# A change to a kernel

A Trainium2 kernel in raw Bass. Each change is traced through the code before it is run; then its result is given, and at the end why.

## The inputs

From the reference program:

~~~python
kernel_name = 'mk_perceiver_d1_seqx_r8_b33bd4'
~~~

The reference program's inputs, by name, type and shape:

~~~text
x: float32 [4, 128, 128]
ctx_1024: float32 [4, 2048, 128]
L0_xattn_w_q: float32 [128, 1024]
L0_xattn_w_k: float32 [128, 1024]
L0_xattn_w_v: float32 [128, 1024]
L0_xattn_w_o: float32 [1024, 128]
L0_attn_W_Q: float32 [8, 128, 16]
L0_attn_W_K: float32 [8, 128, 16]
L0_attn_W_V: float32 [8, 128, 16]
L0_attn_W_G: float32 [128, 128]
L0_attn_W_O: float32 [128, 128]
L0_attn_gn_weight: float32 [128]
L0_attn_gn_bias: float32 [128]
L0_ffn_q_nw: float32 [255, 128]
L0_ffn_q_nb: float32 [255]
L0_ffn_q_w1: float32 [256, 128, 16]
L0_ffn_q_b1: float32 [256, 16]
L0_ffn_q_w2: float32 [256, 16, 128]
L0_ffn_q_b2: float32 [256, 128]
L0_ffn_k_nw: float32 [255, 128]
L0_ffn_k_nb: float32 [255]
L0_ffn_k_w1: float32 [256, 128, 16]
L0_ffn_k_b1: float32 [256, 16]
L0_ffn_k_w2: float32 [256, 16, 128]
L0_ffn_k_b2: float32 [256, 128]
L0_ffn_v_nw: float32 [255, 128]
L0_ffn_v_nb: float32 [255]
L0_ffn_v_w1: float32 [256, 128, 16]
L0_ffn_v_b1: float32 [256, 16]
L0_ffn_v_w2: float32 [256, 16, 128]
L0_ffn_v_b2: float32 [256, 128]
L0_ffn_f_nw: float32 [255, 128]
L0_ffn_f_nb: float32 [255]
L0_ffn_f_w1: float32 [256, 128, 16]
L0_ffn_f_b1: float32 [256, 16]
L0_ffn_f_w2: float32 [256, 16, 128]
L0_ffn_f_b2: float32 [256, 128]
~~~

## The kernel

This version passes the check below. Parts that the changes do not touch are left out, as marked.

~~~python
import concourse.bass as bass
from concourse import mybir
from contextlib import ExitStack
F32 = mybir.dt.float32
F32R = mybir.dt.float32r
I32 = mybir.dt.int32
ALU = mybir.AluOpType
ACT = mybir.ActivationFunctionType
AXX = mybir.AxisListType.X
P = 128
D = 128
B = 4
NK = 2048
H, DH = 16, 64
HEADS = B * H
PAIRS = HEADS // 2
PPB = H // 2
KT = NK // P
CH = 4
KPC = KT // CH
RH, RE = 8, 16
LEAVES, NODES, DEPTH, LW = 256, 255, 8, 16
W1 = D * LW
UP_ROW = W1 + LW
DOWN_ROW = W1 + D
EPS = 1e-5
QSCALE = DH ** -0.5
FSCALE = D ** -0.5
PE_AT = dict(of="PE", proj=44, xn1_t=46, qk=47, vg=48, score0=49, score1=50, yv=51, gated_t=53.5, wo=54, xf_t=57,
             logits=58, logits_v=59, qk_t=70, att=71, attp_t=72, attv=73, y_t=74, logits_f=75)
ACT_AT = dict(of="ACT", xn1_t=47, qk=48, vg=49, gated_t=54, xf_t=58, down0=64, down1=66, down2=68, qk_t=71,
              att=72, attp_t=73, y_t=75, gelu=86, down3=88)
DVE_AT = dict(of="DVE", x1=45, silu=49, decay0=50, decay1=51, norm=52, x2=55, xl=56, turns=59, route=59,
              route_v=61, hid0=63, hid1=65, out0=66, hid2=67, out1=68, out2=70, attmax=72, y=74, turns_f=76,
              route_f=77, hid3=85, out3=90)
POOL_AT = dict(of="Pool", xn1=45, rope=48, mask_q=48, gate=52, xl=55, xf=56, cur=57, gather_up01=59,
               gather_down01=59, up0=61, up1=63, gather_up2=64, down0=65, gather_down2=66, up2=66, down1=67, down2=69, cur_f=72, gather3=77,
               up3=81, down3=89)
BEFORE_LAST_AT = {
    ("PE", "qk_t"): 81.5, ("PE", "att"): 82, ("PE", "attp_t"): 83, ("PE", "attv"): 84, ("PE", "y_t"): 85,
    ("PE", "logits_f"): 85.5,
    ("ACT", "down1"): 74, ("ACT", "down2"): 74, ("ACT", "qk_t"): 82, ("ACT", "att"): 83, ("ACT", "attp_t"): 84,
    ("ACT", "y_t"): 85, ("ACT", "gelu"): 95, ("ACT", "down3"): 96,
    ("DVE", "out0"): 71, ("DVE", "hid2"): 71, ("DVE", "out1"): 78, ("DVE", "out2"): 81,
    ("DVE", "attmax"): 83, ("DVE", "y"): 85, ("DVE", "turns_f"): 86, ("DVE", "route_f"): 86, ("DVE", "hid3"): 94,
    ("DVE", "out3"): 96,
    ("Pool", "gather_down2"): 66, ("Pool", "down1"): 70, ("Pool", "down2"): 74, ("Pool", "cur_f"): 76,
    ("Pool", "gather3"): 86, ("Pool", "up3"): 90, ("Pool", "down3"): 94,
}
LAST_AT = {
    ("ACT", "down0"): 66, ("ACT", "down1"): 68, ("ACT", "down2"): 70, ("DVE", "hid2"): 65,
    ("Pool", "gather_up2"): 60, ("Pool", "up1"): 62, ("Pool", "gather_down01"): 63, ("Pool", "gather_down2"): 63,
    ("Pool", "up2"): 63,
}
LAST = max(int(u) for t in (PE_AT, ACT_AT, DVE_AT, POOL_AT) for u in t.values() if u != t["of"])
SLOTS = H * (B - 1) + LAST // 2 + 1
def steps_at(table, slot, place):
    moved = {B - 2: BEFORE_LAST_AT, B - 1: LAST_AT}
    return [(k, b) for b in range(B) for k, u in table.items()
            if k != "of" and 2 * H * b + moved.get(b, {}).get((table["of"], k), u) == 2 * slot + place]
def shares(b, t):
    if b == B - 1:
        return (11, 10, 0, False) if t < 3 else (8, 5, 6, False)
    if b == B - 2 and t:
        return (10 if t == 2 else LW), 8, 0, False
    return LW, LW // 2, 0, True
def query_pair(slot):
    return (slot + 2) // 2 if slot % 2 == 0 and (slot + 2) // 2 < PAIRS else None
def ot_pair(slot):
    return (slot - 6) // 2 if slot % 2 == 0 and 0 <= (slot - 6) // 2 < PAIRS else None
def o_pair(slot):
    return (slot - 5) // 2 if slot % 2 and 0 <= (slot - 5) // 2 < PAIRS else None
def wqk_pair(slot):
    return (slot + 3) // 2 if slot % 2 and (slot + 3) // 2 < PPB else None
def ring_items(slot):
    out = [("T", slot - 2, g) for g in range(CH)] if 0 <= slot - 2 < HEADS else []
    if any(pair(slot) is not None for pair in (query_pair, ot_pair, o_pair, wqk_pair)):
        out.append(("X", slot, 0))
    return out
RING, BY_DVE, BY_ACT = {}, {}, {}
for _slot in range(SLOTS):
    for _item in ring_items(_slot):
        RING[_item] = len(RING)
        if _item[0] == "T" or query_pair(_slot) is not None:
            BY_DVE[_item] = len(BY_DVE) + 1
        if _item[0] == "X" and any(pair(_slot) is not None for pair in (ot_pair, o_pair, wqk_pair)):
            BY_ACT[_item] = len(BY_ACT) + 1
RING_ORDER = list(RING)
def program(nc, x, ctx_rows, ctx_t, wq_t, wk_t, w_v, w_o, w_small, xpos, decay, head_mask, gn_wb, node_w,
            node_b, up_rows, down_rows, leaf_ids, ident_in, out):
    es = ExitStack()
    with es:
        def sb(name, shape, dt=F32):
            return es.enter_context(nc.sbuf_tensor(name, shape, dt))
        def pb(name, shape):
            return es.enter_context(nc.psum_tensor(name, shape, F32))
        def sem(name):
            return es.enter_context(nc.semaphore(name))
# ... lines 99 to 104 left out
        q_hi, q_lo = sb("q_hi", [P, 2, 2 * P], F32R), sb("q_lo", [P, 2, 2 * P], F32R)
        wqk_room = sb("wqk_room", [P, UP_ROW])
        wqk = wqk_room[:, 0:H * D].rearrange("p (h d) -> p h d", h=H)
        wv = sb("wv", [P, H * DH])
        wo = sb("wo", [P, PPB, D])
        x_sb = sb("x_sb", [P, B, D])
        xn_t = sb("xn_t", [P, B, P])
        av_sb = sb("av_sb", [P, 2 * P])
        o_sb = sb("o_sb", [P, 2, DH])
        ot_sb = sb("ot_sb", [P, PPB, P])
        chunk_max = sb("chunk_max", [P, 2, 2])
        neg_max = sb("neg_max", [P, HEADS])
        sums = sb("sums", [P, HEADS, 2])
        sum_all = sb("sum_all", [P, HEADS])
        rsum = sb("rsum", [P, HEADS])
        ident = sb("ident", [P, P])
# ... lines 121 to 130 left out
        var = sb("var", [P, RH])
        rstd = sb("rstd", [P, RH])
        half = sb("half", [P, 2, RH])
        x1, x2, xf, y = sb("x1", [P, D]), sb("x2", [P, D]), sb("xf", [P, D]), sb("y", [P, D])
        xn1_sb, tr_sb = sb("xn1_sb", [P, D]), sb("tr_sb", [P, 2, P])
        qk_ab, qk_x = sb("qk_ab", [P, 4, P]), sb("qk_x", [P, 2, P])
        qk_a, qk_b = qk_ab[:, 0:2, :], qk_ab[:, 2:4, :]
        xl = qk_b[:, 0, :]
        v_sb, silu = sb("v_sb", [P, D]), sb("silu", [P, D])
# ... lines 140 to 143 left out
        gate = ysq
        right = sb("right", [P, 3, NODES], I32)
        cur = sb("cur", [P, 3, LEAVES // 2])
        idx = sb("idx", [P, 4], I32)
        leaf = [sb("leaf0", [P, UP_ROW])] + [sb(f"leaf{i}", [P, DOWN_ROW]) for i in (1, 2, 3)]
        prob_room = prob[:].rearrange("p a k -> p (a k)")
        wq_rows, wk_rows = (leaf[i][0:DH, 0:H * D].rearrange("p (h d) -> p h d", h=H) for i in (0, 1))
        def by_head(w):
            return w.rearrange("(h p) d -> p h d", p=DH)
        def by_key_tile(chunk):
            return chunk.rearrange("p (k d) -> p k d", d=D)
        def up_rows_at(b, t):
            return wqk_room[:] if (b, t) == (B - 1, 2) else leaf[(0, 1, 0, 2)[t]][:, 0:UP_ROW]
        def down_rows_at(b, t):
            return prob_room[:, 0:DOWN_ROW] if (b, t) == (B - 1, 2) else leaf[(2, 3, 1, 3)[t]][:]
# ... lines 159 to 165 left out
        ps_ring = pb("ps_ring", [P, 2, 512])
        ps_av = pb("ps_av", [P, 512])
        ps_m = pb("ps_m", [P, 512])
        ps_rest = [ps_m[:]] * (B - 1) + [ps_s[:, 0:512]]
        names = """
            ld_x ld_wqk ld_st0 ld_st1 ld_st2 ld_st3 ld_wvo ld_rest got_up0 got_up1 got_up2
            got_up3 got_down0 got_down1 got_down2 got_down3 ct_hi_ready c_hi_ready stored
            var_ready rstd_ready xn_ready xnt_done xnt_ready ld_wqk_rest wqk_done wqk_ready
            q0_done q0_ready ct_split c_split s_done negmax_ready exp_done ring_filled ring_free
            ring_taken hi_done av_done av_taken dve_link pool_link proj_done xn1_ready xn1t_done
            xn1t_ready gatedt_ready xft_ready qkt_ready apt_ready yt_ready qk_done qk_copied
            qkx_ready qmask_ready vg_done v_ready eg_ready silu_ready rsum_ready sc_done
            sm_ready y_done gated_ready gatedt_done wo_done xf_ready xft_done lg_done mask_ready
# ... lines 179 to 181 left out
        S = {n: sem(n) for n in names}
        block = es.enter_context(nc.Block())
        def part(pair, kt):
            return (0, kt) if kt < KT // 2 else (1 + pair % 2, kt - KT // 2)
        def h_done(b, t):
            return (S["h_ready"], 3 * b + t + 1) if t < 3 else (S["gelu_done"], b + 1)
        def variances(b, i):
            return 2 + 4 * b + i
        def store(sp, b):
            sp.wait_ge(S["out_ready"], b + 1)
            sp.dma_start(out[b], res[:]).then_inc(S["stored"], 16)
        @block.sync
        def _(sp):
            def load_ct(i):
                b, c = i // CH, i % CH
                if b:
                    sp.wait_ge(S["c_split"], CH * (b - 1) + c + 1)
                sp.dma_start(stage[:, c, :], ctx_t[b, :, 512 * c:512 * (c + 1)]).then_inc(S[f"ld_st{c}"], 16)
            def load_c(i):
                b, c = i // CH, i % CH
                sp.wait_ge(S["ct_split"], i + 1)
                rows = ctx_rows[b, 512 * c:512 * (c + 1), :]
                sp.dma_start(by_key_tile(stage[:, c, :]), rows.rearrange("(k p) d -> p k d", p=P))\
                    .then_inc(S[f"ld_st{c}"], 16)
            sp.dma_start(x_sb[:], x.rearrange("b p d -> p b d")).then_inc(S["ld_x"], 16)
            for c in range(CH):
                load_ct(c)
            sp.dma_start(wq_rows[:, 4:H, :], by_head(wq_t)[:, 4:H, :]).then_inc(S["ld_wqk_rest"], 16)
            sp.dma_start(wk_rows[:, 4:H, :], by_head(wk_t)[:, 4:H, :]).then_inc(S["ld_wqk_rest"], 16)
            sp.dma_start(wv[:], w_v).then_inc(S["ld_wvo"], 16)
            sp.dma_start(wo[:], w_o.rearrange("(i p) n -> p i n", p=P)).then_inc(S["ld_wvo"], 16)
            sp.dma_start(wsm[:], w_small).then_inc(S["ld_rest"], 16)
            sp.dma_start(xp[:], xpos).then_inc(S["ld_rest"], 16)
            sp.dma_start(dec[:], decay).then_inc(S["ld_rest"], 16)
            sp.dma_start(hmask[:], head_mask).then_inc(S["ld_rest"], 16)
            sp.dma_start(gn[:], gn_wb.partition_broadcast(P)).then_inc(S["ld_rest"], 16)
            sp.dma_start(nw[:], node_w).then_inc(S["ld_rest"], 16)
            sp.dma_start(nb[:], node_b.partition_broadcast(P)).then_inc(S["ld_rest"], 16)
            sp.dma_start(lid[:], leaf_ids.partition_broadcast(P)).then_inc(S["ld_rest"], 16)
            for c in range(CH):
                load_c(c)
            for b in range(B):
                if b + 1 < B:
                    for c in range(CH):
                        load_ct(CH * (b + 1) + c)
                    for c in range(CH):
                        load_c(CH * (b + 1) + c)
                if b >= 1:
                    store(sp, b - 1)
            store(sp, B - 1)
            sp.wait_ge(S["stored"], 16 * B)
        @block.tensor
        def _(pe):
            def mm(o, l, r, start=True, stop=True):
                return nc.tensor.matmul(o, l, r, start=start, stop=stop)
            def ring_slot(item):
                i = RING[item]
                if i >= 2:
                    before = RING_ORDER[i - 2]
                    if before in BY_DVE:
                        pe.wait_ge(S["ring_free"], BY_DVE[before])
                    if before in BY_ACT:
                        pe.wait_ge(S["ring_taken"], BY_ACT[before])
                return ps_ring[:, i % 2, :]
            def rest(k, b):
                m, tr, xn1 = ps_rest[b], transposed[b], normed[b]
                if k == "proj":
                    pe.wait_ge(S["ring_taken"], BY_ACT[("X", H * b + 2 * (PPB - 1) + 6, 0)])
                    if b == B - 1:
                        pe.wait_ge(S["exp_done"], 2 * HEADS)
                    elif b >= 1:
                        pe.wait_ge(S["maskf_ready"], b)
                    for i in range(PPB):
                        last = mm(m[:, 0:P], ot_sb[:, i, :], wo[:, i, :], i == 0, i == PPB - 1)
                    last.then_inc(S["proj_done"], 1)
                elif k == "xn1_t":
                    pe.wait_ge(S["xn1_ready"], b + 1)
                    nc.tensor.transpose(m[:, P:2 * P], xn1, ident[:]).then_inc(S["xn1t_done"], 1)
                elif k == "qk":
                    pe.wait_ge(S["xn1t_ready"], b + 1)
# ... lines 262 to 334 left out
            def transposes(n, g):
                pe.wait_ge(S["exp_done"], 2 * n + g // 2 + 1)
                o = ring_slot(("T", n, g))
                for i in range(KPC):
                    k = (KPC * g + i) * P
                    last = nc.tensor.transpose(o[:, i * P:(i + 1) * P], prob[:, n % 2, k:k + P], ident[:])
                last.then_inc(S["ring_filled"], 1)
            def context_half(pair, half_no):
                b = pair // PPB
                pe.wait_ge(S["ring_free"], BY_DVE[("T", 2 * pair + 1, 2 * half_no + 1)])
                if pair % PPB == 0:
                    pe.wait_ge(S["c_split"], CH * b + 2 * (half_no + 1))
                if half_no == 0 and pair >= 1:
                    pe.wait_ge(S["av_taken"], pair)
                for kt in range(8 * half_no, 8 * half_no + 8):
                    pp, row = part(pair, kt)
                    first, end = kt == 0, kt == KT - 1
                    mm(ps_av[:, 0:2 * P], c_hi[:, kt, :], pt_hi[:, pp, row, :], first, False)
                    mm(ps_av[:, 0:2 * P], c_hi[:, kt, :], pt_lo[:, pp, row, :], False, False)
                    last = mm(ps_av[:, 0:2 * P], c_lo[:, kt, :], pt_hi[:, pp, row, :], False, end)
                last.then_inc(S["av_done"], 1)
            def queries(pair, o):
                for j in range(2):
                    last = mm(o[:, j * P:(j + 1) * P], wqk[:, (2 * pair + j) % H, :], xn_t[:, pair // PPB, :])
                return last
            def wqk_products(pair, o):
                for j in range(2):
                    last = mm(o[:, j * D:(j + 1) * D], wq_rows[:, 2 * pair + j, :], wk_rows[:, 2 * pair + j, :])
                return last
            pe.wait_ge(S["ld_wqk"], 48)
            wqk_products(0, ps_av[:, 0:2 * D])
            wqk_products(1, ps_av[:, 2 * D:4 * D]).then_inc(S["wqk_done"], 1)
            pe.wait_ge(S["xn_ready"], 1)
            for t in range(B):
# ... lines 369 to 373 left out
            for s in range(SLOTS):
# ... lines 375 to 383 left out
                    transposes(tr, 3)
                for k, b in steps_at(PE_AT, s, 0):
                    rest(k, b)
                if s % 2 and 0 <= (s - 3) // 2 < PAIRS:
                    context_half((s - 3) // 2, 0)
                if s % 2 == 0 and 0 <= (s - 4) // 2 < PAIRS:
                    context_half((s - 4) // 2, 1)
                for k, b in steps_at(PE_AT, s, 1):
                    rest(k, b)
                if ("X", s, 0) in RING:
                    o = ring_slot(("X", s, 0))
                    if query_pair(s) is not None:
                        if 2 <= query_pair(s) < PPB:
                            pe.wait_ge(S["ring_taken"], BY_ACT[("X", s - 1, 0)])
                        last = queries(query_pair(s), o)
                    if wqk_pair(s) is not None:
                        pe.wait_ge(S["ld_wqk_rest"], 32)
                        last = wqk_products(wqk_pair(s), o[:, P:3 * P])
                    if ot_pair(s) is not None:
                        pe.wait_ge(S["ring_taken"], BY_ACT[("X", s - 1, 0)])
                        last = nc.tensor.transpose(o[:, 256:256 + P], o_sb[:].rearrange("p a b -> p (a b)"), ident[:])
                    if o_pair(s) is not None:
                        pair = o_pair(s)
                        if pair == 0:
                            pe.wait_ge(S["ld_wvo"], 32)
                        pe.wait_ge(S["av_taken"], pair + 1)
                        for j in range(2):
                            h = (2 * pair + j) % H
                            last = mm(o[:, DH * j:DH * (j + 1)], av_sb[:, j * P:(j + 1) * P],
                                      wv[:, DH * h:DH * (h + 1)])
                    last.then_inc(S["ring_filled"], 1)
                for k, b in steps_at(PE_AT, s, 1.5):
                    rest(k, b)
        @block.scalar
        def _(act):
            def rest(k, b):
                m, tr, xn1 = ps_rest[b], transposed[b], normed[b]
                if k == "xn1_t":
                    if b == B - 1:
                        act.wait_ge(S["c_split"], CH * B)
                    act.wait_ge(S["xn1t_done"], b + 1)
                    nc.scalar.copy(tr[:, 0, :], m[:, P:2 * P]).then_inc(S["xn1t_ready"], 1)
                elif k == "qk":
                    act.wait_ge(S["qk_done"], b + 1)
                    nc.scalar.copy(qk_ab[:].rearrange("p a b -> p (a b)"), m).then_inc(S["qk_copied"], 1)
                elif k == "vg":
                    act.wait_ge(S["vg_done"], b + 1)
                    act.wait_ge(S["qkx_ready"], b + 1)
                    nc.scalar.copy(v_sb[:], m[:, 0:P]).then_inc(S["v_ready"], 1)
                    nc.scalar.copy(gate, m[:, P:2 * P])
                    nc.scalar.activation(silu[:], m[:, P:2 * P], ACT.Exp, scale=-1.0).then_inc(S["eg_ready"], 1)
                elif k == "gated_t":
                    act.wait_ge(S["gatedt_done"], b + 1)
                    nc.scalar.copy(tr[:, 1, :], m[:, P:2 * P]).then_inc(S["gatedt_ready"], 1)
                elif k == "xf_t":
                    act.wait_ge(S["xft_done"], b + 1)
                    nc.scalar.copy(tr[:, 0, :], m[:, 0:P]).then_inc(S["xft_ready"], 1)
                elif k == "qk_t":
                    act.wait_ge(S["qkt_done"], b + 1)
                    nc.scalar.copy(tr.rearrange("p a b -> p (a b)"), m[:, 0:2 * P])\
                        .then_inc(S["qkt_ready"], 1)
                elif k == "att":
                    act.wait_ge(S["nm_ready"], b + 1)
                    nc.scalar.activation(xn1, m[:, 2 * P:3 * P], ACT.Exp, bias=att_nm[:], scale=FSCALE,
                                         accum_out=att_sum[:]).then_inc(S["ap_ready"], 1)
                elif k == "attp_t":
                    act.wait_ge(S["apt_done"], b + 1)
                    nc.scalar.copy(tr[:, 0, :], m[:, 3 * P:4 * P]).then_inc(S["apt_ready"], 1)
                elif k == "y_t":
                    act.wait_ge(S["yt_done"], b + 1)
                    nc.scalar.copy(tr[:, 1, :], m[:, P:2 * P]).then_inc(S["yt_ready"], 1)
                elif k == "gelu":
                    act.wait_ge(S["ff_pre"], b + 1)
                    nc.scalar.activation(hid[:, 3, :], hid[:, 3, :], ACT.Gelu).then_inc(S["gelu_done"], 1)
            def down_part(b, t, second):
                if not second:
                    act.wait_ge(*h_done(b, t))
                    act.wait_ge(S[f"got_down{t}"], 16 * (b + 1))
                w, n = down_rows_at(b, t), shares(b, t)[1]
                for l in range(n // 4, n) if second else range(n // 4):
                    last = nc.scalar.activation(w[:, D * l:D * (l + 1)], w[:, D * l:D * (l + 1)], ACT.Copy,
                                                scale=hid[:, t, l:l + 1])
                if second:
                    last.then_inc(S["weighed"], 1)
            def upper_ct(i):
                b, c = i // CH, i % CH
                act.wait_ge(S[f"ld_st{c}"], 16 * (2 * b + 1))
                if b:
                    act.wait_ge(S["s_done"], CH * (H * b - 1) + c + 1)
                nc.scalar.copy(ct_hi[:, 512 * c:512 * (c + 1)], stage[:, c, :]).then_inc(S["ct_hi_ready"], 1)
            def upper_c(i):
                b, c = i // CH, i % CH
                act.wait_ge(S[f"ld_st{c}"], 16 * (2 * b + 2))
                if b:
                    act.wait_ge(S["av_done"], 2 * PPB * b - 1 + c // 2)
                nc.scalar.copy(c_hi[:, KPC * c:KPC * (c + 1), :], by_key_tile(stage[:, c, :]))\
                    .then_inc(S["c_hi_ready"], 1)
            act.dma_start(wq_rows[:, 0:4, :], by_head(wq_t)[:, 0:4, :]).then_inc(S["ld_wqk"], 16)
            act.dma_start(wk_rows[:, 0:4, :], by_head(wk_t)[:, 0:4, :]).then_inc(S["ld_wqk"], 16)
            act.dma_start(ident[:], ident_in).then_inc(S["ld_wqk"], 16)
            def wqk_scaled(first, count, src):
                return nc.scalar.activation(wqk[:, first:first + count, :], src.rearrange("p (h d) -> p h d", d=D),
                                            ACT.Copy, scale=QSCALE)
            upper_ct(0)
            upper_ct(1)
            act.wait_ge(S["wqk_done"], 1)
            wqk_scaled(0, 4, ps_av[:]).then_inc(S["wqk_ready"], 1)
            act.wait_ge(S["xnt_done"], 1)
            nc.scalar.copy(xn_t[:].rearrange("p b t -> p (b t)"), ps_m[:]).then_inc(S["xnt_ready"], 1)
            act.wait_ge(S["q0_done"], 1)
            nc.scalar.copy(q_hi[:, 0, :], ps_m[:, 0:2 * P]).then_inc(S["hi_done"], 1)
            for c in range(2, CH):
                upper_ct(c)
            for s in range(SLOTS):
# ... lines 498 to 505 left out
                if s % H == 0 and 0 < s // H < B:
                    upper_ct(CH * (s // H) + 2)
                    upper_ct(CH * (s // H) + 3)
                if ("X", s - 1, 0) in RING:
                    i = RING[("X", s - 1, 0)]
                    act.wait_ge(S["ring_filled"], i + 1)
                    if ot_pair(s - 1) is not None:
                        nc.scalar.copy(ot_sb[:, ot_pair(s - 1) % PPB, :], ps_ring[:, i % 2, 256:256 + P])\
                            .then_inc(S["ring_taken"], 1)
                    if query_pair(s - 1) is not None:
                        nc.scalar.copy(q_hi[:, query_pair(s - 1) % 2, :], ps_ring[:, i % 2, 0:2 * P])\
                            .then_inc(S["hi_done"], 1)
                    if wqk_pair(s - 1) is not None:
                        last = wqk_scaled(2 * wqk_pair(s - 1), 2, ps_ring[:, i % 2, P:3 * P])
                        if o_pair(s - 1) is None:
                            last.then_inc(S["ring_taken"], 1)
                    if o_pair(s - 1) is not None:
                        pair = o_pair(s - 1)
                        act.wait_ge(S["rsum_ready"], pair + 1)
                        for j in range(2):
                            last = nc.scalar.activation(o_sb[:, j, :], ps_ring[:, i % 2, DH * j:DH * (j + 1)],
                                                        ACT.Copy, scale=rsum[:, 2 * pair + j:2 * pair + j + 1])
                        last.then_inc(S["ring_taken"], 1)
                taken = (s - 5) // 2
                if s % 2 and 0 <= taken < PAIRS:
                    act.wait_ge(S["av_done"], 2 * taken + 2)
                    nc.scalar.copy(av_sb[:], ps_av[:, 0:2 * P]).then_inc(S["av_taken"], 1)
                for g in range(CH):
                    for k, b in steps_at(ACT_AT, s, 0):
# ... lines 535 to 554 left out
                        upper_c(CH * entry + 2 + g)
                for k, b in steps_at(ACT_AT, s, 1):
                    rest(k, b)
        @block.vector
        def _(dve):
            links = [0]
            his = [0]
            def link(ins):
                links[0] += 1
                ins.then_inc(S["dve_link"], 1)
                dve.wait_ge(S["dve_link"], links[0])
            def tt(o, a, b_, op):
                return nc.vector.tensor_tensor(o, a, b_, op)
            def statistics(src, eps, scale=1.0):
                link(nc.vector.bn_stats(st6[:, 0, :], src))
                link(nc.vector.bn_aggr(mv[:, 0, :], st6[:, 0, :]))
                nc.vector.tensor_scalar(var[:, 0:1], mv[:, 0, 1:2], scale, eps, ALU.mult, ALU.add)\
                    .then_inc(S["var_ready"], 1)
            def route(first, count):
                mine = cur[:, first:first + count, :]
                for level in range(DEPTH - 1, -1, -1):
                    n = 1 << level
                    by_node = mine.rearrange("p t (n w) -> p t n w", n=n)
                    if level == DEPTH - 1:
                        take = lid[:, 1:2, :].to_broadcast([P, count, LEAVES // 2])
                    else:
                        take = by_node[:, :, :, LEAVES // 4 // n]
                    link(nc.vector.copy_predicated(by_node[:, :, :, 0],
                                                   right[:, first:first + count, n - 1:2 * n - 1], take))
# ... lines 584 to 600 left out
            def leaf_output(b, t):
# ... lines 602 to 613 left out
                link(nc.vector.reduce_sum(tree[:, t, :], by_channel, axis=AXX))
                tt(tree[:, t, :], tree[:, t, :], rows[:, W1:DOWN_ROW], ALU.add).then_inc(S["leaf_taken"], 1)
            def groups(ap):
                return ap.rearrange("p (h v) -> p h v", h=RH)
            def rest(k, b):
                m, tr, xn1 = ps_rest[b], transposed[b], normed[b]
                if k == "x1":
                    dve.wait_ge(S["proj_done"], b + 1)
                    link(tt(x1[:], m[:, 0:P], x_sb[:, b, :], ALU.add))
                    statistics(x1[:], EPS)
                elif k == "silu":
                    dve.wait_ge(S["eg_ready"], b + 1)
                    link(nc.vector.tensor_scalar_add(silu[:], silu[:], 1.0))
                    link(nc.vector.reciprocal(silu[:], silu[:]))
                    tt(silu[:], gate, silu[:], ALU.mult).then_inc(S["silu_ready"], 1)
                elif k in ("decay0", "decay1"):
                    second = int(k == "decay1")
# ... lines 631 to 643 left out
                        .then_inc(S["var_ready"], 1)
                elif k == "x2":
                    dve.wait_ge(S["wo_done"], b + 1)
                    link(tt(x2[:], m[:, 2 * P:3 * P], x1[:], ALU.add))
                    statistics(x2[:], EPS)
                elif k == "xl":
                    dve.wait_ge(S["xl_ready"], b + 1)
# ... lines 651 to 715 left out
            def lower(n, g):
                i = RING[("T", n, g)]
                his[0] += 1
                dve.wait_ge(S["hi_done"], his[0])
                pp, row = part(n // 2, KPC * g)
                at = (slice(None), pp, slice(row, row + KPC), slice(P * (n % 2), P * (n % 2 + 1)))
                tt(pt_lo[at], ps_ring[:, i % 2, :].rearrange("p (k q) -> p k q", k=KPC), pt_hi[at].bitcast(F32),
                   ALU.subtract).then_inc(S["ring_free"], 1)
            def max_half(n, e):
                dve.wait_ge(S["s_done"], CH * n + 2 * e + 2)
                links[0] += 1
                nc.vector.reduce_max(chunk_max[:, n % 2, e:e + 1], ps_s[:, 1024 * e:1024 * (e + 1)], axis=AXX)\
                    .then_inc(S["dve_link"], 1)
            for s in range(SLOTS):
                n, tr = s, s - 2
                if query_pair(s - 1) is not None:
                    i, j = RING[("X", s - 1, 0)], query_pair(s - 1) % 2
                    his[0] += 1
                    dve.wait_ge(S["hi_done"], his[0])
                    tt(q_lo[:, j, :], ps_ring[:, i % 2, 0:2 * P], q_hi[:, j, :].bitcast(F32), ALU.subtract)\
                        .then_inc(S["ring_free"], 1)
                trs = 0 <= tr < HEADS
                if trs:
                    lower(tr, 0)
                    lower(tr, 1)
# ... lines 741 to 759 left out
        def _(pool):
            links = [0]
            def link(ins):
                links[0] += 1
                ins.then_inc(S["pool_link"], 1)
                pool.wait_ge(S["pool_link"], links[0])
            def root(column, n, src, sign=-1):
                return nc.gpsimd.tensor_tensor(rstd[:, column:column + n], src, half[:, int(sign > 0), 0:n], ALU.pow)
            def normalised(dst, src):
                return nc.gpsimd.tensor_scalar(dst, src, mv[:, 0, 0:1], rstd[:, 0:1], ALU.subtract, ALU.mult)
            def split_ct(i):
                c = i % CH
                o = slice(512 * c, 512 * (c + 1))
                pool.wait_ge(S["ct_hi_ready"], i + 1)
                nc.gpsimd.tensor_tensor(ct_lo[:, o], stage[:, i % CH, :], ct_hi[:, o].bitcast(F32), ALU.subtract)\
                    .then_inc(S["ct_split"], 1)
            def split_c(i):
                c = i % CH
                o = slice(KPC * c, KPC * (c + 1))
                pool.wait_ge(S["c_hi_ready"], i + 1)
                nc.gpsimd.tensor_tensor(c_lo[:, o, :], by_key_tile(stage[:, c, :]), c_hi[:, o, :].bitcast(F32),
                                        ALU.subtract)\
                    .then_inc(S["c_split"], 1)
            def gather_up(b, t):
                nc.gpsimd.indirect_dma_start(
                    out=up_rows_at(b, t), out_offset=None, in_=up_rows[t],
                    in_offset=bass.IndirectOffsetOnAxis(ap=idx[:, t:t + 1], axis=0),
                ).then_inc(S[f"got_up{t}"], 16)
            def gather_down(b, t):
                nc.gpsimd.indirect_dma_start(
                    out=down_rows_at(b, t), out_offset=None, in_=down_rows[t],
                    in_offset=bass.IndirectOffsetOnAxis(ap=idx[:, t:t + 1], axis=0),
                ).then_inc(S[f"got_down{t}"], 16)
            def up(b, t):
                n = shares(b, t)[0]
                src = (xf if t < 3 else y)[:].rearrange("p (o d) -> p o d", o=1).to_broadcast([P, n, D])
                pool.wait_ge(S[f"got_up{t}"], 16 * (b + 1))
                w = up_rows_at(b, t)[:, 0:n * D].rearrange("p (l d) -> p l d", l=n)
                nc.gpsimd.tensor_tensor(w, w, src, ALU.mult).then_inc(S["up_ready"], 1)
# ... lines 799 to 814 left out
            def rest(k, b):
                m, tr, xn1 = ps_rest[b], transposed[b], normed[b]
                last = b == B - 1
                if k == "xn1":
                    pool.wait_ge(S["var_ready"], variances(b, 0))
                    link(root(0, 1, var[:, 0:1]))
                    if b == B - 1:
                        pool.wait_ge(S["c_split"], CH * B)
                    normalised(xn1, x1[:]).then_inc(S["xn1_ready"], 1)
                elif k == "rope":
                    pool.wait_ge(S["qk_copied"], b + 1)
                    link(nc.gpsimd.tensor_tensor(qk_ab[:], qk_ab[:], xp[:], ALU.mult))
                    nc.gpsimd.tensor_tensor(qk_x[:], qk_a, qk_b, ALU.add).then_inc(S["qkx_ready"], 1)
                elif k == "mask_q":
                    pool.wait_ge(S["qkx_ready"], b + 1)
# ... lines 830 to 915 left out
def _xpos_tables(np):
# ... lines 917 to 920 left out
    scale = (base[None, :] ** (pos[:, None] / f(512.0))).astype(f)
# ... lines 922 to 924 left out
    sign = np.tile(np.array([-1.0, 1.0], f), half)
    out = []
    for trig, sg in ((cos, None), (sin, sign)):
        for sc in (scale, (f(1.0) / scale).astype(f)):
            t = np.repeat((trig * sc).astype(f), 2, axis=-1)
            t = t if sg is None else t * sg[None, :]
            out.append(np.tile(t.T, (RH, 1)))
    return np.ascontiguousarray(np.stack(out, 1).astype(f))
def _decay(np):
    f = np.float32
    lo, hi = np.log(1.0 / 32.0), np.log(1.0 / 512.0)
    gam = (f(1.0) - np.exp(np.linspace(lo, hi, RH).astype(f)).astype(f)).astype(f)
    n, m = np.arange(P)[None, :], np.arange(P)[:, None]
    e = (n - m).astype(f)[None] * np.log(gam).astype(f)[:, None, None]
    d = np.where((n >= m)[None], np.exp(np.minimum(e, 0)), 0.0).astype(f)
    return np.ascontiguousarray(d.transpose(1, 0, 2))
def kernel(**inputs):
# ... lines 942 to 948 left out
    wq, wk, wv = (heads(g[f"L0_attn_W_{c}"]) for c in "QKV")
    small = np.stack([wq, wk, wq[:, swap], wk[:, swap], wv, g["L0_attn_W_G"], g["L0_attn_W_O"]], 1)
    trees = "qkvf"
    def rows(t, n):
        w = g[f"L0_ffn_{t}_w{n}"]
        w = (w.transpose(0, 2, 1) if n == 1 else w).reshape(LEAVES, W1)
        return np.concatenate([w, g[f"L0_ffn_{t}_b{n}"]], 1)
# ... lines 956 to 978 left out
    ap = {k[:-5]: nc.dram_tensor(k, v.shape, mb.dt.from_np(v.dtype), kind="ExternalInput").ap()
          for k, v in arrays.items()}
    out = nc.dram_tensor("out_dram", (B, P, D), mb.dt.float32, kind="ExternalOutput").ap()
# ... lines 982 to 986 left out
~~~

## The check

Each version is built for the chip and then run in the instruction-level simulator with its race detector on. The run must end, and the outputs must be finite and agree with the reference within bounds. A version can fail by a data race, a semaphore race, a deadlock, NaN or inf, wrong values, a read of memory that it has not written, or a refusal by the build. The simulator fills memory that was never written with NaN and refuses most reads of bytes that still belong to an earlier tile.

## Change 1, to the kernel above

~~~diff
--- before.py
+++ after.py
@@ -26,31 +26,31 @@
 EPS = 1e-5
 QSCALE = DH ** -0.5
 FSCALE = D ** -0.5
-PE_AT = dict(of="PE", proj=44, xn1_t=46, qk=47, vg=48, score0=49, score1=50, yv=51, gated_t=53.5, wo=54, xf_t=57,
-             logits=58, logits_v=59, qk_t=70, att=71, attp_t=72, attv=73, y_t=74, logits_f=75)
-ACT_AT = dict(of="ACT", xn1_t=47, qk=48, vg=49, gated_t=54, xf_t=58, down0=64, down1=66, down2=68, qk_t=71,
-              att=72, attp_t=73, y_t=75, gelu=86, down3=88)
-DVE_AT = dict(of="DVE", x1=45, silu=49, decay0=50, decay1=51, norm=52, x2=55, xl=56, turns=59, route=59,
-              route_v=61, hid0=63, hid1=65, out0=66, hid2=67, out1=68, out2=70, attmax=72, y=74, turns_f=76,
-              route_f=77, hid3=85, out3=90)
-POOL_AT = dict(of="Pool", xn1=45, rope=48, mask_q=48, gate=52, xl=55, xf=56, cur=57, gather_up01=59,
-               gather_down01=59, up0=61, up1=63, gather_up2=64, down0=65, gather_down2=66, up2=66, down1=67, down2=69, cur_f=72, gather3=77,
-               up3=81, down3=89)
+PE_AT = dict(of="PE", xn1_t=42, qk=43, vg=44, score0=45, score1=46, yv=47, gated_t=49.5, wo=50, xf_t=53,
+             logits=54, logits_v=55, qk_t=66, att=67, attp_t=68, attv=69, y_t=70, logits_f=71)
+ACT_AT = dict(of="ACT", xn1_t=43, qk=44, vg=45, gated_t=50, xf_t=54, down0=60, down1=62, down2=64, qk_t=67,
+              att=68, attp_t=69, y_t=71, gelu=82, down3=84)
+DVE_AT = dict(of="DVE", x1=41, silu=45, decay0=46, decay1=47, norm=48, x2=51, xl=52, turns=55, route=55,
+              route_v=57, hid0=59, hid1=61, out0=62, hid2=63, out1=64, out2=66, attmax=68, y=70, turns_f=72,
+              route_f=73, hid3=81, out3=86)
+POOL_AT = dict(of="Pool", xn1=41, rope=44, mask_q=44, gate=48, xl=51, xf=52, cur=53, gather_up01=55,
+               gather_down01=55, up0=57, up1=59, gather_up2=60, down0=61, gather_down2=62, up2=62, down1=63, down2=65, cur_f=68, gather3=73,
+               up3=77, down3=85)
 BEFORE_LAST_AT = {
-    ("PE", "qk_t"): 81.5, ("PE", "att"): 82, ("PE", "attp_t"): 83, ("PE", "attv"): 84, ("PE", "y_t"): 85,
-    ("PE", "logits_f"): 85.5,
-    ("ACT", "down1"): 74, ("ACT", "down2"): 74, ("ACT", "qk_t"): 82, ("ACT", "att"): 83, ("ACT", "attp_t"): 84,
-    ("ACT", "y_t"): 85, ("ACT", "gelu"): 95, ("ACT", "down3"): 96,
-    ("DVE", "out0"): 71, ("DVE", "hid2"): 71, ("DVE", "out1"): 78, ("DVE", "out2"): 81,
-    ("DVE", "attmax"): 83, ("DVE", "y"): 85, ("DVE", "turns_f"): 86, ("DVE", "route_f"): 86, ("DVE", "hid3"): 94,
-    ("DVE", "out3"): 96,
-    ("Pool", "gather_down2"): 66, ("Pool", "down1"): 70, ("Pool", "down2"): 74, ("Pool", "cur_f"): 76,
-    ("Pool", "gather3"): 86, ("Pool", "up3"): 90, ("Pool", "down3"): 94,
+    ("PE", "qk_t"): 77.5, ("PE", "att"): 78, ("PE", "attp_t"): 79, ("PE", "attv"): 80, ("PE", "y_t"): 81,
+    ("PE", "logits_f"): 81.5,
+    ("ACT", "down1"): 70, ("ACT", "down2"): 70, ("ACT", "qk_t"): 78, ("ACT", "att"): 79, ("ACT", "attp_t"): 80,
+    ("ACT", "y_t"): 81, ("ACT", "gelu"): 91, ("ACT", "down3"): 92,
+    ("DVE", "out0"): 67, ("DVE", "hid2"): 67, ("DVE", "out1"): 74, ("DVE", "out2"): 77,
+    ("DVE", "attmax"): 79, ("DVE", "y"): 81, ("DVE", "turns_f"): 82, ("DVE", "route_f"): 82, ("DVE", "hid3"): 90,
+    ("DVE", "out3"): 92,
+    ("Pool", "gather_down2"): 62, ("Pool", "down1"): 66, ("Pool", "down2"): 70, ("Pool", "cur_f"): 72,
+    ("Pool", "gather3"): 82, ("Pool", "up3"): 86, ("Pool", "down3"): 90,
 }
 LAST_AT = {
-    ("ACT", "down0"): 66, ("ACT", "down1"): 68, ("ACT", "down2"): 70, ("DVE", "hid2"): 65,
-    ("Pool", "gather_up2"): 60, ("Pool", "up1"): 62, ("Pool", "gather_down01"): 63, ("Pool", "gather_down2"): 63,
-    ("Pool", "up2"): 63,
+    ("ACT", "down0"): 62, ("ACT", "down1"): 64, ("ACT", "down2"): 66, ("DVE", "hid2"): 61,
+    ("Pool", "gather_up2"): 56, ("Pool", "up1"): 58, ("Pool", "gather_down01"): 59, ("Pool", "gather_down2"): 59,
+    ("Pool", "up2"): 59,
 }
 LAST = max(int(u) for t in (PE_AT, ACT_AT, DVE_AT, POOL_AT) for u in t.values() if u != t["of"])
 SLOTS = H * (B - 1) + LAST // 2 + 1
@@ -66,24 +66,23 @@
     return LW, LW // 2, 0, True
 def query_pair(slot):
     return (slot + 2) // 2 if slot % 2 == 0 and (slot + 2) // 2 < PAIRS else None
-def ot_pair(slot):
-    return (slot - 6) // 2 if slot % 2 == 0 and 0 <= (slot - 6) // 2 < PAIRS else None
 def o_pair(slot):
     return (slot - 5) // 2 if slot % 2 and 0 <= (slot - 5) // 2 < PAIRS else None
 def wqk_pair(slot):
     return (slot + 3) // 2 if slot % 2 and (slot + 3) // 2 < PPB else None
 def ring_items(slot):
     out = [("T", slot - 2, g) for g in range(CH)] if 0 <= slot - 2 < HEADS else []
-    if any(pair(slot) is not None for pair in (query_pair, ot_pair, o_pair, wqk_pair)):
+    if any(pair(slot) is not None for pair in (query_pair, o_pair, wqk_pair)):
         out.append(("X", slot, 0))
     return out
+VALUE_PE = {2: "turn0", 4: "join0", 6: "join1", 8: "turn1", 10: "join2", 12: "join3"}
 RING, BY_DVE, BY_ACT = {}, {}, {}
 for _slot in range(SLOTS):
     for _item in ring_items(_slot):
         RING[_item] = len(RING)
-        if _item[0] == "T" or query_pair(_slot) is not None:
+        if _item[0] == "T" or query_pair(_slot) is not None or o_pair(_slot) is not None:
             BY_DVE[_item] = len(BY_DVE) + 1
-        if _item[0] == "X" and any(pair(_slot) is not None for pair in (ot_pair, o_pair, wqk_pair)):
+        if _item[0] == "X" and wqk_pair(_slot) is not None:
             BY_ACT[_item] = len(BY_ACT) + 1
 RING_ORDER = list(RING)
 def program(nc, x, ctx_rows, ctx_t, wq_t, wk_t, w_v, w_o, w_small, xpos, decay, head_mask, gn_wb, node_w,
@@ -105,13 +104,10 @@
         q_hi, q_lo = sb("q_hi", [P, 2, 2 * P], F32R), sb("q_lo", [P, 2, 2 * P], F32R)
         wqk_room = sb("wqk_room", [P, UP_ROW])
         wqk = wqk_room[:, 0:H * D].rearrange("p (h d) -> p h d", h=H)
-        wv = sb("wv", [P, H * DH])
-        wo = sb("wo", [P, PPB, D])
+        wvo = sb("wvo", [P, H, D])
         x_sb = sb("x_sb", [P, B, D])
         xn_t = sb("xn_t", [P, B, P])
         av_sb = sb("av_sb", [P, 2 * P])
-        o_sb = sb("o_sb", [P, 2, DH])
-        ot_sb = sb("ot_sb", [P, PPB, P])
         chunk_max = sb("chunk_max", [P, 2, 2])
         neg_max = sb("neg_max", [P, HEADS])
         sums = sb("sums", [P, HEADS, 2])
@@ -131,7 +127,7 @@
         var = sb("var", [P, RH])
         rstd = sb("rstd", [P, RH])
         half = sb("half", [P, 2, RH])
-        x1, x2, xf, y = sb("x1", [P, D]), sb("x2", [P, D]), sb("xf", [P, D]), sb("y", [P, D])
+        x2, xf, y = sb("x2", [P, D]), sb("xf", [P, D]), sb("y", [P, D])
         xn1_sb, tr_sb = sb("xn1_sb", [P, D]), sb("tr_sb", [P, 2, P])
         qk_ab, qk_x = sb("qk_ab", [P, 4, P]), sb("qk_x", [P, 2, P])
         qk_a, qk_b = qk_ab[:, 0:2, :], qk_ab[:, 2:4, :]
@@ -147,6 +143,9 @@
         idx = sb("idx", [P, 4], I32)
         leaf = [sb("leaf0", [P, UP_ROW])] + [sb(f"leaf{i}", [P, DOWN_ROW]) for i in (1, 2, 3)]
         prob_room = prob[:].rearrange("p a k -> p (a k)")
+        wv = leaf[2][:, 0:H * DH]
+        wo = leaf[2][:, H * DH:2 * H * DH].rearrange("p (i n) -> p i n", i=PPB)
+        wv_t = leaf[3][:, 0:H * DH].rearrange("p (i n) -> p i n", i=PPB)
         wq_rows, wk_rows = (leaf[i][0:DH, 0:H * D].rearrange("p (h d) -> p h d", h=H) for i in (0, 1))
         def by_head(w):
             return w.rearrange("(h p) d -> p h d", p=DH)
@@ -172,7 +171,7 @@
             got_up3 got_down0 got_down1 got_down2 got_down3 ct_hi_ready c_hi_ready stored
             var_ready rstd_ready xn_ready xnt_done xnt_ready ld_wqk_rest wqk_done wqk_ready
             q0_done q0_ready ct_split c_split s_done negmax_ready exp_done ring_filled ring_free
-            ring_taken hi_done av_done av_taken dve_link pool_link proj_done xn1_ready xn1t_done
+            ring_taken hi_done av_done av_taken dve_link pool_link wv_turned wvt_ready wvo_done wvo_ready xn1_ready xn1t_done
             xn1t_ready gatedt_ready xft_ready qkt_ready apt_ready yt_ready qk_done qk_copied
             qkx_ready qmask_ready vg_done v_ready eg_ready silu_ready rsum_ready sc_done
             sm_ready y_done gated_ready gatedt_done wo_done xf_ready xft_done lg_done mask_ready
@@ -208,8 +207,8 @@
                 load_ct(c)
             sp.dma_start(wq_rows[:, 4:H, :], by_head(wq_t)[:, 4:H, :]).then_inc(S["ld_wqk_rest"], 16)
             sp.dma_start(wk_rows[:, 4:H, :], by_head(wk_t)[:, 4:H, :]).then_inc(S["ld_wqk_rest"], 16)
-            sp.dma_start(wv[:], w_v).then_inc(S["ld_wvo"], 16)
-            sp.dma_start(wo[:], w_o.rearrange("(i p) n -> p i n", p=P)).then_inc(S["ld_wvo"], 16)
+            sp.dma_start(wv, w_v).then_inc(S["ld_wvo"], 16)
+            sp.dma_start(wo, w_o.rearrange("(i p) n -> p i n", p=P)).then_inc(S["ld_wvo"], 16)
             sp.dma_start(wsm[:], w_small).then_inc(S["ld_rest"], 16)
             sp.dma_start(xp[:], xpos).then_inc(S["ld_rest"], 16)
             sp.dma_start(dec[:], decay).then_inc(S["ld_rest"], 16)
@@ -245,16 +244,11 @@
                 return ps_ring[:, i % 2, :]
             def rest(k, b):
                 m, tr, xn1 = ps_rest[b], transposed[b], normed[b]
-                if k == "proj":
-                    pe.wait_ge(S["ring_taken"], BY_ACT[("X", H * b + 2 * (PPB - 1) + 6, 0)])
+                if k == "xn1_t":
                     if b == B - 1:
                         pe.wait_ge(S["exp_done"], 2 * HEADS)
                     elif b >= 1:
                         pe.wait_ge(S["maskf_ready"], b)
-                    for i in range(PPB):
-                        last = mm(m[:, 0:P], ot_sb[:, i, :], wo[:, i, :], i == 0, i == PPB - 1)
-                    last.then_inc(S["proj_done"], 1)
-                elif k == "xn1_t":
                     pe.wait_ge(S["xn1_ready"], b + 1)
                     nc.tensor.transpose(m[:, P:2 * P], xn1, ident[:]).then_inc(S["xn1t_done"], 1)
                 elif k == "qk":
@@ -361,6 +355,26 @@
                 for j in range(2):
                     last = mm(o[:, j * D:(j + 1) * D], wq_rows[:, 2 * pair + j, :], wk_rows[:, 2 * pair + j, :])
                 return last
+            def value_products(k):
+                i = int(k[4])
+                if k[:4] == "turn":
+                    if i == 0:
+                        pe.wait_ge(S["ld_wvo"], 32)
+                        pe.wait_ge(S["q0_ready"], 1)
+                    else:
+                        pe.wait_ge(S["wvo_ready"], 2)
+                    for p in range(4):
+                        last = nc.tensor.transpose(ps_m[:, p * P:(p + 1) * P], wv[:, P * (4 * i + p):P * (4 * i + p + 1)],
+                                                   ident[:])
+                    last.then_inc(S["wv_turned"], 1)
+                else:
+                    pe.wait_ge(S["wvt_ready"], i // 2 + 1)
+                    if i % 2:
+                        pe.wait_ge(S["wvo_ready"], i)
+                    for h in range(4):
+                        own = slice(DH * (h % 2), DH * (h % 2 + 1))
+                        last = mm(ps_m[:, h * D:(h + 1) * D], wv_t[own, 2 * i + h // 2, :], wo[own, 2 * i + h // 2, :])
+                    last.then_inc(S["wvo_done"], 1)
             pe.wait_ge(S["ld_wqk"], 48)
             wqk_products(0, ps_av[:, 0:2 * D])
             wqk_products(1, ps_av[:, 2 * D:4 * D]).then_inc(S["wqk_done"], 1)
@@ -384,6 +398,8 @@
                     transposes(tr, 3)
                 for k, b in steps_at(PE_AT, s, 0):
                     rest(k, b)
+                if s in VALUE_PE:
+                    value_products(VALUE_PE[s])
                 if s % 2 and 0 <= (s - 3) // 2 < PAIRS:
                     context_half((s - 3) // 2, 0)
                 if s % 2 == 0 and 0 <= (s - 4) // 2 < PAIRS:
@@ -398,19 +414,15 @@
                         last = queries(query_pair(s), o)
                     if wqk_pair(s) is not None:
                         pe.wait_ge(S["ld_wqk_rest"], 32)
-                        last = wqk_products(wqk_pair(s), o[:, P:3 * P])
-                    if ot_pair(s) is not None:
-                        pe.wait_ge(S["ring_taken"], BY_ACT[("X", s - 1, 0)])
-                        last = nc.tensor.transpose(o[:, 256:256 + P], o_sb[:].rearrange("p a b -> p (a b)"), ident[:])
+                        last = wqk_products(wqk_pair(s), o[:, 2 * P:4 * P])
                     if o_pair(s) is not None:
                         pair = o_pair(s)
-                        if pair == 0:
-                            pe.wait_ge(S["ld_wvo"], 32)
+                        if pair % 2 == 0 and pair < PPB:
+                            pe.wait_ge(S["wvo_ready"], pair // 2 + 1)
                         pe.wait_ge(S["av_taken"], pair + 1)
                         for j in range(2):
                             h = (2 * pair + j) % H
-                            last = mm(o[:, DH * j:DH * (j + 1)], av_sb[:, j * P:(j + 1) * P],
-                                      wv[:, DH * h:DH * (h + 1)])
+                            last = mm(o[:, j * P:(j + 1) * P], av_sb[:, j * P:(j + 1) * P], wvo[:, h, :])
                     last.then_inc(S["ring_filled"], 1)
                 for k, b in steps_at(PE_AT, s, 1.5):
                     rest(k, b)
@@ -484,6 +496,16 @@
             def wqk_scaled(first, count, src):
                 return nc.scalar.activation(wqk[:, first:first + count, :], src.rearrange("p (h d) -> p h d", d=D),
                                             ACT.Copy, scale=QSCALE)
+            def value_copy(k):
+                i = int(k[4])
+                if k[:4] == "turn":
+                    act.wait_ge(S["wv_turned"], i + 1)
+                    nc.scalar.copy(wv_t[:, 4 * i:4 * i + 4, :].rearrange("p i n -> p (i n)"), ps_m[:])\
+                        .then_inc(S["wvt_ready"], 1)
+                else:
+                    act.wait_ge(S["wvo_done"], i + 1)
+                    nc.scalar.copy(wvo[:, 4 * i:4 * i + 4, :].rearrange("p h n -> p (h n)"), ps_m[:])\
+                        .then_inc(S["wvo_ready"], 1)
             upper_ct(0)
             upper_ct(1)
             act.wait_ge(S["wqk_done"], 1)
@@ -506,26 +528,14 @@
                 if s % H == 0 and 0 < s // H < B:
                     upper_ct(CH * (s // H) + 2)
                     upper_ct(CH * (s // H) + 3)
-                if ("X", s - 1, 0) in RING:
+                if s and (query_pair(s - 1) is not None or wqk_pair(s - 1) is not None):
                     i = RING[("X", s - 1, 0)]
                     act.wait_ge(S["ring_filled"], i + 1)
-                    if ot_pair(s - 1) is not None:
-                        nc.scalar.copy(ot_sb[:, ot_pair(s - 1) % PPB, :], ps_ring[:, i % 2, 256:256 + P])\
-                            .then_inc(S["ring_taken"], 1)
                     if query_pair(s - 1) is not None:
                         nc.scalar.copy(q_hi[:, query_pair(s - 1) % 2, :], ps_ring[:, i % 2, 0:2 * P])\
                             .then_inc(S["hi_done"], 1)
                     if wqk_pair(s - 1) is not None:
-                        last = wqk_scaled(2 * wqk_pair(s - 1), 2, ps_ring[:, i % 2, P:3 * P])
-                        if o_pair(s - 1) is None:
-                            last.then_inc(S["ring_taken"], 1)
-                    if o_pair(s - 1) is not None:
-                        pair = o_pair(s - 1)
-                        act.wait_ge(S["rsum_ready"], pair + 1)
-                        for j in range(2):
-                            last = nc.scalar.activation(o_sb[:, j, :], ps_ring[:, i % 2, DH * j:DH * (j + 1)],
-                                                        ACT.Copy, scale=rsum[:, 2 * pair + j:2 * pair + j + 1])
-                        last.then_inc(S["ring_taken"], 1)
+                        wqk_scaled(2 * wqk_pair(s - 1), 2, ps_ring[:, i % 2, 2 * P:4 * P]).then_inc(S["ring_taken"], 1)
                 taken = (s - 5) // 2
                 if s % 2 and 0 <= taken < PAIRS:
                     act.wait_ge(S["av_done"], 2 * taken + 2)
@@ -555,6 +565,8 @@
                         upper_c(CH * entry + 2 + g)
                 for k, b in steps_at(ACT_AT, s, 1):
                     rest(k, b)
+                if s in VALUE_PE:
+                    value_copy(VALUE_PE[s])
         @block.vector
         def _(dve):
             links = [0]
@@ -618,9 +630,8 @@
             def rest(k, b):
                 m, tr, xn1 = ps_rest[b], transposed[b], normed[b]
                 if k == "x1":
-                    dve.wait_ge(S["proj_done"], b + 1)
-                    link(tt(x1[:], m[:, 0:P], x_sb[:, b, :], ALU.add))
-                    statistics(x1[:], EPS)
+                    dve.wait_ge(S["ring_free"], BY_DVE[("X", H * b + 2 * PPB + 3, 0)])
+                    statistics(x_sb[:, b, :], EPS)
                 elif k == "silu":
                     dve.wait_ge(S["eg_ready"], b + 1)
                     link(nc.vector.tensor_scalar_add(silu[:], silu[:], 1.0))
@@ -644,7 +655,7 @@
                         .then_inc(S["var_ready"], 1)
                 elif k == "x2":
                     dve.wait_ge(S["wo_done"], b + 1)
-                    link(tt(x2[:], m[:, 2 * P:3 * P], x1[:], ALU.add))
+                    link(tt(x2[:], m[:, 2 * P:3 * P], x_sb[:, b, :], ALU.add))
                     statistics(x2[:], EPS)
                 elif k == "xl":
                     dve.wait_ge(S["xl_ready"], b + 1)
@@ -734,6 +745,17 @@
                     dve.wait_ge(S["hi_done"], his[0])
                     tt(q_lo[:, j, :], ps_ring[:, i % 2, 0:2 * P], q_hi[:, j, :].bitcast(F32), ALU.subtract)\
                         .then_inc(S["ring_free"], 1)
+                if o_pair(s - 1) is not None:
+                    pair, i = o_pair(s - 1), RING[("X", s - 1, 0)]
+                    mine = x_sb[:, pair // PPB, :]
+                    dve.wait_ge(S["ring_filled"], i + 1)
+                    dve.wait_ge(S["rsum_ready"], pair + 1)
+                    if pair % PPB:
+                        dve.wait_ge(S["ring_free"], BY_DVE[("X", s - 3, 0)])
+                    link(nc.vector.scalar_tensor_tensor(mine, ps_ring[:, i % 2, 0:P], rsum[:, 2 * pair:2 * pair + 1],
+                                                        mine, ALU.mult, ALU.add))
+                    nc.vector.scalar_tensor_tensor(mine, ps_ring[:, i % 2, P:2 * P], rsum[:, 2 * pair + 1:2 * pair + 2],
+                                                   mine, ALU.mult, ALU.add).then_inc(S["ring_free"], 1)
                 trs = 0 <= tr < HEADS
                 if trs:
                     lower(tr, 0)
@@ -820,7 +842,7 @@
                     link(root(0, 1, var[:, 0:1]))
                     if b == B - 1:
                         pool.wait_ge(S["c_split"], CH * B)
-                    normalised(xn1, x1[:]).then_inc(S["xn1_ready"], 1)
+                    normalised(xn1, x_sb[:, b, :]).then_inc(S["xn1_ready"], 1)
                 elif k == "rope":
                     pool.wait_ge(S["qk_copied"], b + 1)
                     link(nc.gpsimd.tensor_tensor(qk_ab[:], qk_ab[:], xp[:], ALU.mult))
~~~

### Trace

1. The hunks, in order.
   - Schedule tables: every entry drops by 4 half-slots, and `proj` goes.
   - Ring: `ot_pair` goes. `BY_DVE` gains o-pair slots, and `BY_ACT` keeps only wqk slots. `VALUE_PE` is new.
   - SBUF: `wvo` is added, and `o_sb`, `ot_sb`, `x1`, `wv`, `wo` are dropped. Views `wv`, `wo` lie in `leaf[2]`, and `wv_t` lies in `leaf[3]`.
   - Semaphores: `wv_turned wvt_ready wvo_done wvo_ready` replace `proj_done`.
   - Sync: the two loads target the new views.
   - PE: the projection goes, and its exp/maskf waits move to `xn1_t`. `value_products` works on `ps_m`. The o products are [P, 2P] at o[:, 0:2P], and wqk products move to 2P:4P.
   - ACT: `value_copy` is added, and the o and ot copies go.
   - DVE: two `scalar_tensor_tensor` per pair accumulate into `x_sb`. `x1` and `x2` read `x_sb`.
   - Pool: `xn1` reads `x_sb`.

2. Space. Removed per partition: 4096 + 4096 + 512 + 4096 + 512 = 13312 bytes. Added: 16·128·4 = 8192. The total shrinks. `leaf[2]` has 2176 columns, and `wv` plus `wo` use 2048 of them.

3. Is `leaf[2]` or `leaf[3]` overwritten early? The first gather into `leaf[2]` is `gather_down01` at 55, slot 27. Its indices come from routing on data derived from `x_sb` after pair 7, and pair 6 needs `wvo_ready` ≥ 4. All reads of the weights end by data dependence before that.

4. Value algebra. `turn0` transposes tiles 0..3 of `wv`, and `turn1` tiles 4..7. Join i, h=0..3, takes `wv_t[own, 2i+h//2]` (64 rows) against `wo[own, 2i+h//2]`. For i=0, h=1 that is rows 64..127 of tile 0, which is head 1. The result is Wv_h·Wo_h, so av·`wvo` equals the old two-step product, and the row scale `rsum` commutes with it.

5. `ps_m` handshakes.
   - `turn0` waits `ld_wvo` 32 and `q0_ready`.
   - join0 waits `wvt_ready` 1; join1 waits `wvo_ready` 1.
   - turn1 waits `wvo_ready` 2; join2 waits `wvt_ready` 2.
   - join3 waits `wvo_ready` 3.
   
   Each PE burst follows the ACT copy of the previous one. Slots 2, 4, 6, 8, 10, 12 occur in this order on both engines. Pair 0 (PE slot 5) needs `wvo_ready` 1, made at slot 4. Pair 2 (slot 9) needs 2, made at slot 6. Pair 4 (slot 13) needs 3, from slot 10. Pair 6 (slot 17) needs 4, from slot 12. No cycle appears.

6. Ring counts. DVE at slot s frees X(s-1), then T(s-2,·), the order in which `RING` lists them. Slot 6 frees X(5), then T(4,0..3). Every odd X from 5 to 67 now has a `BY_DVE` number and a matching increment. `BY_ACT` covers X(1), X(3)…X(11), six increments of `ring_taken`. `queries` for pairs 2..7 run at slots 2..12 and wait on X(1)..X(11), all present as keys. `ring_slot` waits for both readers where both exist.

7. `x_sb` accumulation. For pair 1, s=8 waits `BY_DVE[("X",5,0)]`, the previous pair's final write. The first of the two instructions is linked, so the second reads it settled. Pair 8 starts a new batch and needs no such wait. `x1` at 41 is slot 20 for b=0 and waits for X(19), which is pair 7; for b=3 it waits for X(67), pair 31. Original `x_sb` is needed for the first normalisation only, and that precedes `xnt_ready` and all queries. Pool's `xn1` read follows `var_ready`. Operands are legal: one PSUM tensor, one SBUF tensor and a [P,1] scalar, all starting at partition 0.

8. Does the DVE wait on `rsum_ready` close? ACT made that wait at the same slot before. The line that raises it is left out, so nothing is claimed about it.

9. Who reads the X bank at slots where `o_pair` and `wqk_pair` both exist? `wqk_pair` is set for odd s up to 11, and `o_pair` from s=5, so slots 5, 7, 9 and 11 have both. PE fills o[:, 0:2P] and o[:, 2P:4P] in one 2 KiB bank and raises `ring_filled` once. At slot 6 ACT waits `ring_filled` and runs `wqk_scaled(..., ps_ring[:, i % 2, 2 * P:4 * P])`. DVE waits `ring_filled`, `rsum_ready` and, from pair 1, its own earlier `ring_free`, then reads `ps_ring[:, i % 2, 0:P]`. Neither waits for the other's access of this item: DVE has no wait on `ring_taken`, and the printed ACT lines have none on this `ring_free`. The Trainium skill's PSUM page states that ScalarE and VectorE reads in one bank and quadrant collide even at disjoint columns. Before, ACT took both parts of such an item itself. A query item is still ordered by `hi_done`, so that kind of item stays safe.

10. Could another printed chain order the two reads? `rsum_ready` for pair 0 rests on exponentials of heads 0 and 1, older than ACT's slot 6 read. `hi_done` is awaited by DVE only afterwards, in `lower`. Both engines are released by the same increment, so overlap is natural. ACT's left-out lines at the slot head may wait for something, but the printed ones do not close this.

11. The joins have a second bank question. h even uses rows 0..63, h odd rows 64..127, and all four write `ps_m`. These are different row tiles of the array. The skill's PSUM page says that two TensorE writes from different row tiles of one tiling mode into one bank × quadrant also raise the collision, and the tiling account in the Trainium skill's TensorE page lets such matmuls overlap. No wait stands between `h` and `h+1`. The joins start at slot 4, ahead of step 9's place. The old projection used all 128 rows, and the wqk products use rows 0..63 only.

12. The shift. Place 1.5 still decodes: 49.5 gives slot 24 and 77.5 gives slot 38. `xn1_t` for b=3 sits at slot 69 and carries the `exp_done` 128 wait before touching `ps_s`. The b≥1 wait on `maskf_ready` moved with it, so `ps_m` stays guarded.

13. Weighing. Values, counts, ring order and space close. What stays open is bank sharing: row tiles 0 and 64 into `ps_m` at slot 4, and the unordered ACT and DVE reads of one ring bank from slot 6. Both are PSUM bank conflicts by the chip's rules. The doubt is whether the check counts reads against reads or separate row tiles. The forecast is a bank conflict, held with moderate confidence.

Verdict before the run: it fails with a data race (chance of passing: 45 in 100).

### Result

The version failed with a data race.

~~~text
PsumBankConflict: PSUM bank conflict (core 0): PE WRITE(ps_m) and the earlier PE WRITE(ps_m) both use PSUM bank 7, partitions 0-31, and nothing orders them: the earlier instruction is PE instruction #155 and engine PE is only synchronized with PE instructions through #137. PSUM collision: two Tensor Engine matmuls from different row tiles (stationary operands at SBUF partitions 0 and 64, tiling mode 64x128) write the same PSUM bank quadrant (partitions 0-127 and 0-127) without ordering. The PE array runs different row tiles of one tiling mode concurrently; on trn2 this is NRT error 1004 (PSUM_COLLISION) at 4 or more fp32 columns per matmul and silently wrong sums at 1-2 columns.
Prior Instruction I-343 :  PE Matmult wait:S[wvt_ready]>=1 out=[dt.float32@ps_m_set:[[512, 128], [1, 128]]] in=[dt.float32@leaf2_set+1024:[[2176, 64], [1, 128]], dt.float32@leaf3_set:[[2176, 64], [1, 128]]] start_tensor_calc=True stop_tensor_calc=True tile_size=(64, 128) tile_position=(0, 0) 
Current Instruction I-344 :  PE Matmult out=[dt.float32@ps_m_set+128:[[512, 128], [1, 128]]] in=[dt.float32@leaf2_set+140288:[[2176, 64], [1, 128]], dt.float32@leaf3_set+139264:[[2176, 64], [1, 128]]] start_tensor_calc=True stop_tensor_calc=True tile_size=(64, 128) tile_position=(64, 0) 
~~~

## Trying a fix

Step 11 found it: I-343 (tile_position (0, 0)) and I-344 ((64, 0)) are join0's `h` 0 and 1, both into `ps_m`. Even heads must complete before odd ones start. Step 9's ACT and DVE reads need `ring_taken` between them too.

~~~diff
--- before.py
+++ after.py
@@ -372,5 +372,8 @@
                     if i % 2:
                         pe.wait_ge(S["wvo_ready"], i)
-                    for h in range(4):
+                    for h in (0, 2, 1, 3):
+                        if h == 1:
+                            last.then_inc(S["wvo_done"], 1)
+                            pe.wait_ge(S["wvo_done"], 2 * i + 1)
                         own = slice(DH * (h % 2), DH * (h % 2 + 1))
                         last = mm(ps_m[:, h * D:(h + 1) * D], wv_t[own, 2 * i + h // 2, :], wo[own, 2 * i + h // 2, :])
@@ -504,5 +507,5 @@
                         .then_inc(S["wvt_ready"], 1)
                 else:
-                    act.wait_ge(S["wvo_done"], i + 1)
+                    act.wait_ge(S["wvo_done"], 2 * i + 2)
                     nc.scalar.copy(wvo[:, 4 * i:4 * i + 4, :].rearrange("p h n -> p (h n)"), ps_m[:])\
                         .then_inc(S["wvo_ready"], 1)
@@ -751,4 +754,6 @@
                     dve.wait_ge(S["ring_filled"], i + 1)
                     dve.wait_ge(S["rsum_ready"], pair + 1)
+                    if wqk_pair(s - 1) is not None:
+                        dve.wait_ge(S["ring_taken"], BY_ACT[("X", s - 1, 0)])
                     if pair % PPB:
                         dve.wait_ge(S["ring_free"], BY_DVE[("X", s - 3, 0)])
~~~

Each join now raises `wvo_done` twice: PE waits for 2i + 1 between row tiles, and ACT copies at 2i + 2, so the counts close. DVE reads X(5), X(7), X(9) and X(11) only after `wqk_scaled`, which needs no result of that DVE step in the printed lines. The remaining risk is a deadlock or race resting on left-out lines, such as the raiser of `rsum_ready` or the shifted schedule. A pass is more likely than not. Chance of passing: 77 in 100.

The patched version passed the check.

The run confirms that the patched version passes, though it was not run on a chip. It cures the fault: a completed increment now separates the two row tiles in each join, whose overlap is given up. "Even heads must complete before odd ones start" is too strong, since odd before even would do as well. The wait on `ring_taken` gives up the overlapping reads of four items; no run tested it alone.

## Why change 1 failed

The Trainium skill's PSUM page gives the rule: different row tiles of one tiling mode may not write one bank × quadrant at the same time, and software must order them; disjoint columns do not help. Before the change, the projection contracted over all 128 partitions, so it used one row tile. A chip would be harmed too: the page gives error 1004 at 4 or more fp32 columns, and these matmuls have 128.

The trace in hindsight. The forecast was right, and step 11 decided it. Step 12 is false where it says "77.5 gives slot 38": that entry applies to b=2 only, and 64 + 77.5 = 141.5 is slot 70, place 1.5. The result settles step 13's doubt over separate row tiles. It does not settle whether the check counts the ACT and DVE reads of step 9, which the patched version orders by `ring_taken`. Step 7's claim that the first normalisation precedes `xnt_ready`, and step 10's view of `rsum_ready`, rested on left-out lines.

To carry over. When a change splits a matmul's contraction over part of the partitions, check the start partition of its SBUF operands: matmuls from different row tiles of one tiling mode, here at partitions 0 and 64, that write the same PSUM bank and quadrant need an order between them beyond that of the TensorE queue, even at disjoint columns.
